# A change to a kernel

A Trainium2 kernel in raw Bass. Each change is traced through the code before it is run; then its result is given, and at the end why.

## The inputs

The reference program's inputs, by name, type and shape:

~~~text
x: float32 [2, 1024, 256]
cond_1024: float32 [2, 256]
L0_cond_gate_w: float32 [768, 4]
L0_cond_gate_b: float32 [4]
L0_cond_time_w: float32 [256, 8]
L0_cond_time_b: float32 [8]
L0_cond_ew1: float32 [4, 256, 1024]
L0_cond_eb1: float32 [4, 1024]
L0_cond_ew2: float32 [4, 1024, 256]
L0_cond_eb2: float32 [4, 256]
L0_cond_sw1: float32 [256, 1024]
L0_cond_sb1: float32 [1024]
L0_cond_sw2: float32 [1024, 256]
L0_cond_sb2: float32 [256]
L1_cond_W_z: float32 [256, 256]
L1_cond_U_z: float32 [256, 256]
L1_cond_C_z: float32 [256, 256]
L1_cond_b_z: float32 [256]
L1_cond_W_r: float32 [256, 256]
L1_cond_U_r: float32 [256, 256]
L1_cond_C_r: float32 [256, 256]
L1_cond_b_r: float32 [256]
L1_cond_W: float32 [256, 256]
L1_cond_U: float32 [256, 256]
L1_cond_C: float32 [256, 256]
L1_cond_b: float32 [256]
~~~

## The kernel

This version passes the check below. Parts that the changes do not touch are left out, as marked.

~~~python
from contextlib import ExitStack
import numpy as np
import concourse.bass as bass
from concourse import mybir
ALU = mybir.AluOpType
ACT = mybir.ActivationFunctionType
AX = mybir.AxisListType
F32 = mybir.dt.float32
F16 = mybir.dt.float16
BF16 = mybir.dt.bfloat16
I32 = mybir.dt.int32
P = 128
GATES = 3
R, Z, C = range(GATES)
STEPS = 16
GAIN = 2.0 ** 12
FP16_MAX = 65504.0
ROUND = 2 * STEPS
LEAD = 9
FILL = 40
def moe_gru_kernel(nc, x, cond, gate_w, gate_b, time_w, time_b, ew1, eb1, ew2, eb2, sw1, sb1, sw2, sb2,
                   w_z, u_z, c_z, b_z, w_r, u_r, c_r, b_r, w_h, u_h, c_h, b_h, branch_mask, out):
    B, T, D = x.shape
    E, _, H = ew1.shape
    BR = E + 1
    KC = D // P
    TC = P
    CH = T // TC
    COLS = TC * B
    HALF = COLS // 2
    BODIES = TC // STEPS
    HT = H // P
    SC = STEPS * B
    ST = KC * B
    THIRD = T // 3
# ... lines 36 to 40 left out
    UP, DOWN = "up", "down"
# ... lines 42 to 46 left out
    FFN_UNITS = {}
    for t in range(STEPS):
        for window in range(2):
# ... lines 50 to 52 left out
    GELU_STEPS = {t + window: e for (t, window), some in FFN_UNITS.items()
# ... lines 54 to 56 left out
    TAIL_PRODUCTS = {w: (p,) for w, p in zip(windows, products)}
    pieces = [(g, m, b) for g in range(GATES) for m in range(KC) for b in range(B)]
    TAIL_PIECES = {t: [] for t in (6, 7, 8, 9, 10, 11, 12, 13)}
# ... lines 60 to 62 left out
    ROWS = ROW_COND + B * KC
    ctx = ExitStack()
    with ctx:
        def sb(name, shape, dt=F32):
            return ctx.enter_context(nc.sbuf_tensor(name, shape, dt))
        def pb(name):
            return ctx.enter_context(nc.psum_tensor(name, [P, 512], F32))
        def sem(name):
            return ctx.enter_context(nc.semaphore(name))
# ... lines 72 to 94 left out
        h_hist = sb("h_hist", [P, ROUND, 2 * ST])
# ... lines 96 to 99 left out
        ident16 = sb("ident16", [P, P], BF16)
# ... lines 101 to 119 left out
        before = sb("before", [B, E, E])
        rank = sb("rank", [B, E])
        picked = sb("picked", [B, BR])
        spread = sb("spread", [B, BR, B])
        p_parts = sb("p_parts", [P, 2, KC, FILL], F16)
        h_parts = sb("h_parts", [P, 2, FILL // B, 2 * ST], F16)
        HI, LO = range(2)
        tanh_out = sb("tanh_out", [P, 2, ST])
        cand = sb("cand", [P, 2 * ST])
        blend = sb("blend", [P, 2 * ST])
        st = sb("st", [P, 2, ST])
        body_mark = sb("body_mark", [P, 1])
        PP, HH = range(2)
        gate_ps = [pb("r_ps"), pb("z_ps"), pb("c_ps")]
        up_ps = [pb("up0_ps"), pb("up1_ps")]
        y_ps = pb("y_ps")
        xp_ps = [pb("xp0_ps"), pb("xp1_ps")]
        rows_ps = xp_ps[1]
        h_now = h_hist[:, :, :].rearrange("p s (e two) -> p s e two", two=2)[:, :, :, 1]
        c_now = cand[:, :].rearrange("p (e two) -> p e two", two=2)[:, :, 1]
        blend_v = blend[:, :].rearrange("p (e two) -> p e two", two=2)
        gain = lambda g: 2.0 * GAIN if g == C else GAIN
        gate_v = [g[:, 0:KC * SC].rearrange("p (m s b) -> p m s b", m=KC, b=B) for g in gate_ps]
# ... lines 143 to 188 left out
        preact = sem("preact")
        act_done = sem("act_done")
        part_ready = sem("part_ready")
        state = sem("state")
# ... lines 193 to 195 left out
        turned = sem("turned")
        turned_copied = sem("turned_copied")
        out_written = sem("out_written")
        PARTS_STEP, STATE_STEP = 4, 5
        block = ctx.enter_context(nc.Block())
        def scale_tile(engine, c, e, half=None):
            at, width = (0, COLS) if half is None else (half * HALF, HALF)
            cols = hidden[:, e % 2, at:at + width]
            if e in (1, 2):
                w = gate_scale[:, e - 1, bass.ds(c * COLS + at, width)]
            else:
                cols = cols.rearrange("p (t b) -> p t b", b=B)
                w = expert_w[:, e, :].unsqueeze(1).broadcast_to([P, width // B, B])
            engine.tensor_tensor(cols, cols, w, ALU.mult).then_inc(scaled, 2 if half is None else 1)
        @block.sync
        def _(sp):
            for i in range(CH // 2):
                for b in range(B):
                    sp.dma_start(x_rows[:, 2 * i:2 * i + 2, b, :],
                                 x[b, 2 * i * P:(2 * i + 2) * P, :].rearrange("(c p) d -> p c d", p=P)
                                 ).then_inc(x_in[i], 16)
            sp.sem_inc(up_done, BR)
            sp.sem_inc(down_done, BR)
            sp.sem_inc(out_written, 2 * 16)
            def load_tile(c, j):
                units = c * (BODIES * BR) + j * BR
                for e in range(BR):
                    w1 = ew1[e, :, :] if e < E else sw1
                    w2 = ew2[e, :, :] if e < E else sw2
                    sp.wait_ge(up_done, units + (e + 1))
                    sp.dma_start(up_w[:, e, :, :],
                                 w1.rearrange("(k p) n -> p k n", p=P)[:, :, bass.ds(j * P, P)]
                                 ).then_inc(up_in[e], 16)
                    sp.wait_ge(down_done, units + (e + 1))
                    sp.dma_start(down_w[:, e, :], w2[bass.ds(j * P, P), :]).then_inc(down_in[e], 16)
            def store_body(n):
                sp.wait_ge(turned_copied, n + 2)
                for b in range(B):
                    sp.dma_start(out[b, bass.ds(n * STEPS, STEPS), :], out_rows[b:SC:B, :]
                                 ).then_inc(out_written, 16)
            lag = LEAD + 2
            for g in range(GATES):
                sp.dma_start(cf[:, g, :, :], c_in[g].rearrange("(k p) n -> p k n", p=P)).then_inc(cond_mats_in, 16)
            load_tile(0, 0)
            for g in range(GATES):
                for to, source in ((uf, u_in[g]), (wx, w_in[g])):
                    sp.dma_start(to[:, g, :, :], source.rearrange("(k p) n -> p k n", p=P)).then_inc(mats_in, 16)
            with sp.Fori(1, BODIES) as j:
                load_tile(0, j)
            assert lag // BODIES == 1
            with sp.Fori(0, lag % BODIES) as j:
                load_tile(lag // BODIES, j)
            with sp.Fori(lag % BODIES, BODIES) as j:
                load_tile(lag // BODIES, j)
                store_body(j + (lag // BODIES * BODIES - lag))
            with sp.Fori(lag // BODIES + 1, CH) as c:
                with sp.Fori(0, BODIES) as j:
                    load_tile(c, j)
                    store_body(c * BODIES + j - lag)
            with sp.Fori(CH * BODIES - lag, CH * BODIES) as n:
                store_body(n)
            sp.wait_ge(out_written, (CH * BODIES + 1) * 2 * 16)
# ... lines 258 to 272 left out
            def wait_apart(semaphore, value):
                pool.wait_ge(semaphore, value)
                pool.sem_inc(pool_passed, 1)
# ... lines 276 to 291 left out
            def add_body(c, j, first):
                n = c * BODIES + j
                wait_apart(body_h, n + 1)
                for k in range(KC):
                    pool.tensor_scalar(h_true[:, k, :].rearrange("p (s b) -> p s b", b=B),
                                       h_now[:, first:first + STEPS, k * B:(k + 1) * B],
                                       h_unscale[:, :], None, ALU.mult).then_inc(h_unscaled, 1)
                wait_apart(h_unscaled, KC * (n + 3))
                wait_apart(turned, n + 1)
                pool.tensor_tensor(out_feat[:, :, :], h_true[:, :, :],
                                   feat[:, :, bass.ds(c * COLS + j * SC, SC)], ALU.add
                                   ).then_inc(body_added, 1)
            def scale_tiles(c, j):
                for e in range(E):
                    wait_apart(gelu_done, (c * BODIES + j) * (2 * BR) + (2 * e + 3))
                    scale_tile(pool, c, e)
# ... lines 308 to 325 left out
            def body(c, j, first, ffn):
                split(c, j + 1)
                if ffn:
                    scale_tiles(c + 1, j + 1)
                add_body(c, j, first)
            def bodies(c, ffn):
                with pool.Fori(0, BODIES - 2, 2) as j:
                    body(c, j, 0, ffn)
                    body(c, j + 1, STEPS, ffn)
                body(c, BODIES - 2, 0, ffn)
# ... lines 336 to 346 left out
        def _(act):
# ... lines 348 to 375 left out
            def bias1(c, j):
                act.wait_ge(gelu_done, (c * BODIES + j) * (2 * BR) + 1)
                act.sem_inc(act_passed, 1)
                src = small_cols[:, 0:BR * HT].rearrange("p (e t) -> p e t", e=BR)
                act.activation(bias1_now[:, :].unsqueeze(2), src[:, :, bass.ds(j, 1)], ACT.Identity
                               ).then_inc(bias1_ready, 1)
            def gelu_ready(c, j, e):
                units = (c * BODIES + j) * BR
                if e == 0:
                    act.wait_ge(bias1_ready, c * BODIES + j + 1)
                act.wait_ge(up_done, units + (BR + e + 1))
                if e != 1:
                    act.wait_ge(down_done, units + (BR if e == 0 else BR + e - 1))
            def gelu(e, half=None):
                cols = slice(0, COLS) if half is None else slice(half * HALF, (half + 1) * HALF)
                act.activation(hidden[:, e % 2, cols], up_ps[e % 2][:, cols], ACT.Gelu_apprx_tanh,
                               bias=bias1_now[:, e:e + 1]).then_inc(gelu_done, 2 if half is None else 1)
            def gate_tanh(t, g, first):
                act.wait_ge(preact, (first + t) * GATES + g + 1)
                act.activation((c_now if g == C else tanh_out[:, g, :]).rearrange("p (m b) -> p m b", b=B),
                               gate_v[g][:, :, t, :], ACT.Tanh,
                               scale=0.5 / GAIN).then_inc(act_done, 1)
            def input_part(c, g, m, b):
                if m == 0 and b == 0:
                    act.wait_ge(xp_done, c * GATES + (g + 1))
                    if g == 0:
                        act.wait_ge(split_ready, c * BODIES + 1)
                act.activation(
                    xpart[:, g * KC + m, :].rearrange("p (t b) -> p t b", b=B)[:, :, b],
                    xp_ps[g % 2][:, m * COLS:(m + 1) * COLS].rearrange("p (t b) -> p t b", b=B)[:, :, b],
                    ACT.Identity, bias=gate_bias[:, g, m, b:b + 1], scale=gain(g)).then_inc(xp_ready, 1)
            def copy_rows(n):
                act.wait_ge(out_written, n * (2 * 16))
                act.wait_ge(turned, n + 1)
                act.activation(out_rows[:, :], rows_ps[0:SC, 0:D], ACT.Copy).then_inc(turned_copied, 1)
            def gru_body(c, j, first, ffn=None, tail=None):
                for t in range(STEPS):
                    for g in range(GATES):
                        gate_tanh(t, g, first)
                    if ffn and t == 0:
                        bias1(*ffn)
                    if ffn and t in GELU_STEPS:
                        gelu_ready(*ffn, GELU_STEPS[t])
                        gelu(GELU_STEPS[t])
                    if t == 5:
                        copy_rows(c * BODIES + j)
                    if tail is not None:
                        for piece in TAIL_PIECES.get(t, ()):
                            input_part(tail, *piece)
                if first > 0:
                    act.drain()
                    act.sem_inc(preact, -ROUND * GATES)
            def feed_forward(c, j):
                bias1(c, j)
                for e in range(BR):
                    gelu_ready(c, j, e)
                    for half in range(2):
                        gelu(e, half)
            feed_forward(0, 0)
            with act.Fori(1, BODIES) as j:
                feed_forward(0, j)
            act.wait_ge(gbias_made, 1)
            for pieces in TAIL_PIECES.values():
                for piece in pieces:
                    input_part(0, *piece)
            feed_forward(1, 0)
            with act.Fori(0, CH - 2) as c:
                with act.Fori(0, BODIES - 2, 2) as j:
                    gru_body(c, j, 0, ffn=(c + 1, j + 1))
                    gru_body(c, j + 1, STEPS, ffn=(c + 1, j + 2))
                gru_body(c, BODIES - 2, 0, ffn=(c + 1, BODIES - 1))
                gru_body(c, BODIES - 1, STEPS, ffn=(c + 2, 0), tail=c + 1)
            with act.Fori(0, BODIES - 2, 2) as j:
                gru_body(CH - 2, j, 0, ffn=(CH - 1, j + 1))
                gru_body(CH - 2, j + 1, STEPS, ffn=(CH - 1, j + 2))
            gru_body(CH - 2, BODIES - 2, 0, ffn=(CH - 1, BODIES - 1))
            gru_body(CH - 2, BODIES - 1, STEPS, tail=CH - 1)
            with act.Fori(0, BODIES, 2) as j:
                gru_body(CH - 1, j, 0)
                gru_body(CH - 1, j + 1, STEPS)
            copy_rows(CH * BODIES)
        @block.vector
        def _(dve):
            chain = [0]
            def link(ins):
                chain[0] += 1
                ins.then_inc(setup_chain, 1)
                dve.wait_ge(setup_chain, chain[0])
            dve.memset(before[:, :, :], 0.0)
            dve.memset(p_parts[:, :, :, :], 0.0)
            dve.memset(h_parts[:, :, :, :], 0.0).then_inc(part_ready, PARTS_STEP)
            dve.memset(h_hist[:, :, :], 0.0)
            dve.sem_inc(h_unscaled, 2 * KC)
            dve.memset(cand[:, :], 0.0)
            dve.memset(blend[:, :], 0.0)
            link(dve.memset(picked[:, :], 1.0))
            dve.memset(st[:, :, :], 0.0).then_inc(state, STATE_STEP)
            for e in range(1, E):
                dve.memset(before[:, e, 0:e], 1.0)
            link(dve.memset(gate_scale[:, :, :], 0.0))
            def make_rows(lo, hi):
                return dve.tensor_tensor(
                    branch_rows[:, lo * B:hi * B].rearrange("e (t b) -> e t b", b=B),
                    mask_rows[:, lo:hi].unsqueeze(2).broadcast_to([BR, hi - lo, B]),
                    branch_w[:, :].unsqueeze(1).broadcast_to([BR, hi - lo, B]), ALU.mult)
# ... lines 481 to 565 left out
            def residual(c, quarter):
                if quarter == 0:
                    dve.wait_ge(down_done, (c + 1) * (BODIES * BR) + BR)
                k, half = divmod(quarter, 2)
                here = feat[:, k, bass.ds(c * COLS + half * HALF, HALF)]
                at = k * COLS + half * HALF
                dve.tensor_tensor(here, y_ps[:, at:at + HALF], here, ALU.add).then_inc(feat_ready, 1)
            def gru_body(c, j, first, ffn=None, tail=None):
                n = c * BODIES + j
                for t in range(STEPS):
                    gate0 = (first + t) * GATES
                    s0 = (first + t + 1) * STATE_STEP
                    sq = lambda ap: ap.rearrange("p (m b) -> p m b", b=B)
                    tr, tz = sq(tanh_out[:, R, :]), tanh_out[:, Z, :]
                    prev = sq(h_now[:, (first + t - 1) % ROUND, :])
                    p = lambda i: p_parts[:, i, :, 0:B]
                    dve.wait_ge(act_done, gate0 + 1)
                    dve.wait_ge(state, s0 - 1)
                    dve.scalar_tensor_tensor(p(HI), tr, 1.0, prev, ALU.add, ALU.mult).then_inc(part_ready, 1)
                    dve.scalar_tensor_tensor(sq(st[:, PP, :]), tr, 1.0, prev, ALU.add, ALU.mult).then_inc(state, 1)
                    dve.wait_ge(state, s0 + 1)
                    dve.tensor_tensor(p(LO), sq(st[:, PP, :]), p(HI), ALU.subtract).then_inc(part_ready, 1)
                    dve.wait_ge(act_done, gate0 + 2)
                    dve.tensor_scalar(blend_v[:, :, 0], tz, 1.0, half_s[:, :], ALU.add, ALU.mult).then_inc(state, 1)
                    dve.scalar_tensor_tensor(blend_v[:, :, 1], tz, 1.0, st[:, HH, :], ALU.subtract, ALU.mult
                                             ).then_inc(state, 1)
                    dve.wait_ge(act_done, gate0 + 3)
                    dve.wait_ge(state, s0 + 3)
                    if t == 0:
                        dve.wait_ge(h_unscaled, KC * (n + 1))
                    dve.tensor_tensor_scan(h_parts[:, HI, 0, :], cand[:, :], blend[:, :], 0.0, ALU.mult, ALU.add
                                           ).then_inc(part_ready, 1)
                    dve.tensor_tensor_scan(h_hist[:, first + t, :], cand[:, :], blend[:, :], 0.0, ALU.mult, ALU.add
                                           ).then_inc(state, 1)
                    dve.wait_ge(state, s0 + 4)
                    dve.tensor_tensor(h_parts[:, LO, 0, :], h_hist[:, first + t, :], h_parts[:, HI, 0, :],
                                      ALU.subtract).then_inc(part_ready, 1)
                    dve.tensor_scalar(st[:, HH, :], h_now[:, first + t, :], -0.5, None, ALU.mult).then_inc(state, 1)
                    if t == STEPS - 1:
                        dve.memset(body_mark[:, :], 0.0).then_inc(body_h, 1)
                    if tail is not None:
                        for quarter in ((0,), (1,), (2, 3))[t] if t < 3 else ():
                            residual(tail, quarter)
                if first > 0:
                    dve.drain()
                    dve.sem_inc(act_done, -ROUND * GATES)
                    dve.sem_inc(state, -ROUND * STATE_STEP)
            def feed_forward(c, j):
                for e in range(E):
                    for half in range(2):
                        dve.wait_ge(gelu_done, (c * BODIES + j) * (2 * BR) + (2 * e + half + 2))
                        scale_tile(dve, c, e, half)
            with dve.Fori(0, BODIES) as j:
                feed_forward(0, j)
            for quarter in range(4):
                residual(0, quarter)
            make_rows(TC, T).then_inc(rows_made, 1)
            feed_forward(1, 0)
            with dve.Fori(0, CH - 2) as c:
                with dve.Fori(0, BODIES - 2, 2) as j:
                    gru_body(c, j, 0, ffn=(c + 1, j + 1))
                    gru_body(c, j + 1, STEPS, ffn=(c + 1, j + 2))
                gru_body(c, BODIES - 2, 0, ffn=(c + 1, BODIES - 1))
                gru_body(c, BODIES - 1, STEPS, ffn=(c + 2, 0), tail=c + 1)
            with dve.Fori(0, BODIES - 2, 2) as j:
                gru_body(CH - 2, j, 0, ffn=(CH - 1, j + 1))
                gru_body(CH - 2, j + 1, STEPS, ffn=(CH - 1, j + 2))
            gru_body(CH - 2, BODIES - 2, 0, ffn=(CH - 1, BODIES - 1))
            gru_body(CH - 2, BODIES - 1, STEPS, tail=CH - 1)
            with dve.Fori(0, BODIES, 2) as j:
                gru_body(CH - 1, j, 0)
                gru_body(CH - 1, j + 1, STEPS)
        @block.tensor
        def _(pe):
            mm = pe.matmul
# ... lines 641 to 689 left out
            def output_bias(c):
                for m in range(KC):
                    mm(y_ps[:, m * COLS:(m + 1) * COLS], bias2_rows[:, m * P:(m + 1) * P],
                       branch_rows[:, bass.ds(c * COLS, COLS)],
                       start=(m == 0), stop=False, skip_group_check=True)
            def chunk_columns(c):
                flat = feat[:, :, :].rearrange("p k n -> p (k n)")
                cols = {}
                for k in range(KC):
                    for half in range(2):
                        at = k * (T * B) + half * HALF + c * COLS
                        at = at if isinstance(at, int) else pe.snap(at)
                        cols[k, half] = flat[:, bass.ds(at, HALF)]
                        if half == 0:
                            cols[k, None] = flat[:, bass.ds(at, COLS)]
                return cols
            def up_ready(c, j, e):
                n = c * BODIES + j
                pe.wait_ge(up_in[e], (n + 1) * 16)
                if e != 1:
                    pe.wait_ge(gelu_done, n * (2 * BR) + (1 if e == 0 else 2 * e - 1))
            def up(cols, e, k, half=None):
                at, width = (0, COLS) if half is None else (half * HALF, HALF)
                last = mm(up_ps[e % 2][:, at:at + width], up_w[:, e, k, :],
                          cols[k, half],
                          start=(k == 0 and at == 0), stop=(k == KC - 1), skip_group_check=True)
                if k == KC - 1 and half != 0:
                    last.then_inc(up_done, 1)
            def down_ready(c, j, e):
                n = c * BODIES + j
                pe.wait_ge(down_in[e], (n + 1) * 16)
                if e < E:
                    pe.wait_ge(scaled, n * (2 * E) + (2 * e + 2))
                else:
                    pe.wait_ge(gelu_done, (n + 1) * (2 * BR) + 1)
            def down(e, m, half=None):
                at, width = (0, COLS) if half is None else (half * HALF, HALF)
                last = mm(y_ps[:, m * COLS + at:m * COLS + at + width], down_w[:, e, m * P:(m + 1) * P],
                          hidden[:, e % 2, at:at + width],
                          start=False, stop=(m == KC - 1), skip_group_check=True)
                if m == KC - 1 and half != 0:
                    last.then_inc(down_done, 1)
            def gate_input(c, cols, g, m, k):
                if m == 0 and k == 0:
                    if g == 0:
                        pe.wait_ge(feat_ready, (c + 1) * 4)
                    else:
                        pe.wait_ge(xp_ready, c * (GATES * KC * B) + (g - 1) * (KC * B) + 1)
                last = mm(xp_ps[g % 2][:, m * COLS:(m + 1) * COLS], wx[:, g, k, m * P:(m + 1) * P],
                          cols[k, None], start=(m == 0 and k == 0),
                          stop=(k == KC - 1), skip_group_check=True)
                if m == KC - 1 and k == KC - 1:
                    last.then_inc(xp_done, 1)
            def turn_body(n):
                pe.wait_ge(body_added, n + 1)
                for k in range(KC):
                    last = pe.transpose(rows_ps[0:SC, k * P:(k + 1) * P], out_feat[:, k, :], ident[:, :])
                last.then_inc(turned, 1)
            def inject(g, last_of_body):
                for i in range(3):
                    last = mm(gate_ps[g][:, 0:KC * SC], ident16[:, :],
                              xsplit[:, i, g * KC:(g + 1) * KC, :].rearrange("p k n -> p (k n)"),
                              start=(i == 0), stop=(i == 2), skip_group_check=True)
                if last_of_body:
                    last.then_inc(injected, 1)
            def recur(g, t, part, i, weights, stop=False):
                for m in range(KC):
                    for k in range(KC):
                        moving = (p_parts[:, i, k, :] if part is p_parts else
                                  h_parts[:, i, :, (2 * k) * B + 1:(2 * k + 2) * B:2])
                        for at, w in enumerate(weights):
                            last = mm(gate_ps[g][:, m * SC + t * B:m * SC + t * B + FILL],
                                      w[:, g, k, m * P:(m + 1) * P], moving, start=False,
                                      stop=stop and k == KC - 1 and at == len(weights) - 1,
                                      skip_group_check=True)
                return last
            BOTH, HIGH = (u_high, u_mid), (u_high,)
            def gap_work(c, j, t, window, cols, ffn, tail, tail_cols):
                if t == 1 and window == 1:
                    turn_body(c * BODIES + j)
                if tail is not None and t == 3 and window == 0 and ffn:
                    pe.wait_ge(feat_ready, (tail + 1) * 4)
                    output_bias(tail + 1)
                if ffn:
                    if t == 0 and window == 0:
                        up_ready(*ffn, 0)
                    for kind, e, unit in FFN_UNITS[t, window]:
                        if kind == UP:
                            up(cols, e, unit % 2, unit // 2)
                        else:
                            down(e, unit % 2, unit // 2)
                    for kind, e, unit in FFN_UNITS.get((t + window, 1 - window), ()):
                        if unit == 0:
                            (up_ready if kind == UP else down_ready)(*ffn, e)
                if tail is not None:
                    for product in TAIL_PRODUCTS.get((t, window), ()):
                        gate_input(tail, tail_cols, *product)
            def gru_body(c, j, first, cols, ffn=None, tail=None, tail_cols=None, last=False):
                n = c * BODIES + j
                for t in range(STEPS):
                    before_n = (first + t) * PARTS_STEP
                    pe.wait_ge(part_ready, before_n + 3)
                    recur(R, t, h_parts, HI, BOTH)
                    pe.wait_ge(part_ready, before_n + 4)
                    recur(R, t, h_parts, LO, HIGH, stop=True).then_inc(preact, 1)
                    if t == 0:
                        inject(Z, False)
                        inject(C, True)
                    recur(Z, t, h_parts, HI, BOTH)
                    recur(Z, t, h_parts, LO, HIGH, stop=True).then_inc(preact, 1)
                    gap_work(c, j, t, 0, cols, ffn, tail, tail_cols)
                    pe.wait_ge(part_ready, before_n + 5)
                    recur(C, t, p_parts, HI, BOTH)
                    pe.wait_ge(part_ready, before_n + 6)
                    recur(C, t, p_parts, LO, HIGH, stop=True).then_inc(preact, 1)
                    gap_work(c, j, t, 1, cols, ffn, tail, tail_cols)
                    if t == STEPS - 1 and not last:
                        pe.wait_ge(split_ready, n + 3)
                        inject(R, False)
                if first > 0 and not last:
                    pe.drain()
                    pe.sem_inc(part_ready, -ROUND * PARTS_STEP)
            def feed_forward(c, j, cols):
                for e in range(BR + 1):
                    if e < BR:
                        up_ready(c, j, e)
                        for k in range(KC):
                            up(cols, e, k)
                    if e > 0:
                        down_ready(c, j, e - 1)
                        for m in range(KC):
                            down(e - 1, m)
            pe.wait_ge(scales_made, 1)
            output_bias(0)
            with pe.Fori(0, BODIES) as j:
                feed_forward(0, j, chunk_columns(0))
            pe.wait_ge(feat_ready, 4)
            pe.wait_ge(mats_in, 16 * 2 * GATES)
# ... lines 828 to 834 left out
            pe.wait_ge(gbias_made, 1)
            pe.wait_ge(split_ready, 2)
            inject(R, False)
            with pe.Fori(0, CH - 2) as c:
                cols = chunk_columns(c + 1)
                with pe.Fori(0, BODIES - 2, 2) as j:
                    gru_body(c, j, 0, cols, ffn=(c + 1, j + 1))
                    gru_body(c, j + 1, STEPS, cols, ffn=(c + 1, j + 2))
                gru_body(c, BODIES - 2, 0, cols, ffn=(c + 1, BODIES - 1))
                gru_body(c, BODIES - 1, STEPS, chunk_columns(c + 2), ffn=(c + 2, 0), tail=c + 1, tail_cols=cols)
            cols = chunk_columns(CH - 1)
            with pe.Fori(0, BODIES - 2, 2) as j:
                gru_body(CH - 2, j, 0, cols, ffn=(CH - 1, j + 1))
                gru_body(CH - 2, j + 1, STEPS, cols, ffn=(CH - 1, j + 2))
            gru_body(CH - 2, BODIES - 2, 0, cols, ffn=(CH - 1, BODIES - 1))
            gru_body(CH - 2, BODIES - 1, STEPS, None, tail=CH - 1, tail_cols=cols)
            with pe.Fori(0, BODIES - 2, 2) as j:
                gru_body(CH - 1, j, 0, None)
                gru_body(CH - 1, j + 1, STEPS, None)
            gru_body(CH - 1, BODIES - 2, 0, None)
            gru_body(CH - 1, BODIES - 1, STEPS, None, last=True)
            turn_body(CH * BODIES)
_INS = ['x', 'cond_1024', 'L0_cond_gate_w', 'L0_cond_gate_b', 'L0_cond_time_w', 'L0_cond_time_b',
        'L0_cond_ew1', 'L0_cond_eb1', 'L0_cond_ew2', 'L0_cond_eb2', 'L0_cond_sw1', 'L0_cond_sb1',
# ... lines 859 to 861 left out
def kernel(**inputs):
# ... lines 863 to 872 left out
    args = [nc.dram_tensor(name, a.shape, mybir.dt.from_np(a.dtype), kind="ExternalInput").ap()
            for name, a in arrays.items()]
    out = nc.dram_tensor("out", (b, t, d), F32, kind="ExternalOutput").ap()
# ... lines 876 to 879 left out
~~~

## The check

Each version is built for the chip and then run in the instruction-level simulator with its race detector on. The run must end, and the outputs must be finite and agree with the reference within bounds. A version can fail by a data race, a semaphore race, a deadlock, NaN or inf, wrong values, a read of memory that it has not written, or a refusal by the build. The simulator fills memory that was never written with NaN and refuses most reads of bytes that still belong to an earlier tile.

## Change 1, to the kernel above

~~~diff
--- before.py
+++ after.py
@@ -18,6 +18,8 @@
 ROUND = 2 * STEPS
 LEAD = 9
 FILL = 40
+H_FILL = 20
+IDLE_FILL = (256, 512)
 def moe_gru_kernel(nc, x, cond, gate_w, gate_b, time_w, time_b, ew1, eb1, ew2, eb2, sw1, sb1, sw2, sb2,
                    w_z, u_z, c_z, b_z, w_r, u_r, c_r, b_r, w_h, u_h, c_h, b_h, branch_mask, out):
     B, T, D = x.shape
@@ -122,21 +124,25 @@
         picked = sb("picked", [B, BR])
         spread = sb("spread", [B, BR, B])
         p_parts = sb("p_parts", [P, 2, KC, FILL], F16)
+        keep_warm = sb("keep_warm", [P, max(IDLE_FILL)], BF16)
         h_parts = sb("h_parts", [P, 2, FILL // B, 2 * ST], F16)
         HI, LO = range(2)
-        tanh_out = sb("tanh_out", [P, 2, ST])
-        cand = sb("cand", [P, 2 * ST])
         blend = sb("blend", [P, 2 * ST])
-        st = sb("st", [P, 2, ST])
+        half_h = sb("half_h", [P, ST])
         body_mark = sb("body_mark", [P, 1])
-        PP, HH = range(2)
         gate_ps = [pb("r_ps"), pb("z_ps"), pb("c_ps")]
         up_ps = [pb("up0_ps"), pb("up1_ps")]
         y_ps = pb("y_ps")
         xp_ps = [pb("xp0_ps"), pb("xp1_ps")]
         rows_ps = xp_ps[1]
+        AT = 256
+        tanh_r, tanh_z = gate_ps[R][:, AT:AT + ST], gate_ps[Z][:, AT:AT + ST]
+        cand = gate_ps[C][:, AT:AT + 2 * ST]
+        product = gate_ps[R][:, AT + ST:AT + 2 * ST]
+        h_fresh = gate_ps[C][:, AT + 2 * ST:AT + 4 * ST]
         h_now = h_hist[:, :, :].rearrange("p s (e two) -> p s e two", two=2)[:, :, :, 1]
-        c_now = cand[:, :].rearrange("p (e two) -> p e two", two=2)[:, :, 1]
+        h_fresh_v = h_fresh.rearrange("p (e two) -> p e two", two=2)[:, :, 1]
+        c_now = cand.rearrange("p (e two) -> p e two", two=2)[:, :, 1]
         blend_v = blend[:, :].rearrange("p (e two) -> p e two", two=2)
         gain = lambda g: 2.0 * GAIN if g == C else GAIN
         gate_v = [g[:, 0:KC * SC].rearrange("p (m s b) -> p m s b", m=KC, b=B) for g in gate_ps]
@@ -196,8 +202,14 @@
         turned = sem("turned")
         turned_copied = sem("turned_copied")
         out_written = sem("out_written")
-        PARTS_STEP, STATE_STEP = 4, 5
+        PARTS_STEP, STATE_STEP = 4, 6
         block = ctx.enter_context(nc.Block())
+        def ffn_tile(n):
+            tile = n + BODIES + 1
+            return divmod(tile, BODIES) if tile < CH * BODIES else None
+        def tail_chunk(n):
+            c, j = divmod(n, BODIES)
+            return c + 1 if j == BODIES - 1 and c < CH - 1 else None
         def scale_tile(engine, c, e, half=None):
             at, width = (0, COLS) if half is None else (half * HALF, HALF)
             cols = hidden[:, e % 2, at:at + width]
@@ -392,7 +404,7 @@
                                bias=bias1_now[:, e:e + 1]).then_inc(gelu_done, 2 if half is None else 1)
             def gate_tanh(t, g, first):
                 act.wait_ge(preact, (first + t) * GATES + g + 1)
-                act.activation((c_now if g == C else tanh_out[:, g, :]).rearrange("p (m b) -> p m b", b=B),
+                act.activation((c_now, tanh_r, tanh_z)[(g + 1) % GATES].rearrange("p (m b) -> p m b", b=B),
                                gate_v[g][:, :, t, :], ACT.Tanh,
                                scale=0.5 / GAIN).then_inc(act_done, 1)
             def input_part(c, g, m, b):
@@ -408,23 +420,20 @@
                 act.wait_ge(out_written, n * (2 * 16))
                 act.wait_ge(turned, n + 1)
                 act.activation(out_rows[:, :], rows_ps[0:SC, 0:D], ACT.Copy).then_inc(turned_copied, 1)
-            def gru_body(c, j, first, ffn=None, tail=None):
+            def gru_body(n, ffn, tail):
                 for t in range(STEPS):
                     for g in range(GATES):
-                        gate_tanh(t, g, first)
+                        gate_tanh(t, g, n * STEPS)
                     if ffn and t == 0:
                         bias1(*ffn)
                     if ffn and t in GELU_STEPS:
                         gelu_ready(*ffn, GELU_STEPS[t])
                         gelu(GELU_STEPS[t])
                     if t == 5:
-                        copy_rows(c * BODIES + j)
+                        copy_rows(n)
                     if tail is not None:
                         for piece in TAIL_PIECES.get(t, ()):
                             input_part(tail, *piece)
-                if first > 0:
-                    act.drain()
-                    act.sem_inc(preact, -ROUND * GATES)
             def feed_forward(c, j):
                 bias1(c, j)
                 for e in range(BR):
@@ -432,27 +441,15 @@
                     for half in range(2):
                         gelu(e, half)
             feed_forward(0, 0)
-            with act.Fori(1, BODIES) as j:
+            for j in range(1, BODIES):
                 feed_forward(0, j)
             act.wait_ge(gbias_made, 1)
             for pieces in TAIL_PIECES.values():
                 for piece in pieces:
                     input_part(0, *piece)
             feed_forward(1, 0)
-            with act.Fori(0, CH - 2) as c:
-                with act.Fori(0, BODIES - 2, 2) as j:
-                    gru_body(c, j, 0, ffn=(c + 1, j + 1))
-                    gru_body(c, j + 1, STEPS, ffn=(c + 1, j + 2))
-                gru_body(c, BODIES - 2, 0, ffn=(c + 1, BODIES - 1))
-                gru_body(c, BODIES - 1, STEPS, ffn=(c + 2, 0), tail=c + 1)
-            with act.Fori(0, BODIES - 2, 2) as j:
-                gru_body(CH - 2, j, 0, ffn=(CH - 1, j + 1))
-                gru_body(CH - 2, j + 1, STEPS, ffn=(CH - 1, j + 2))
-            gru_body(CH - 2, BODIES - 2, 0, ffn=(CH - 1, BODIES - 1))
-            gru_body(CH - 2, BODIES - 1, STEPS, tail=CH - 1)
-            with act.Fori(0, BODIES, 2) as j:
-                gru_body(CH - 1, j, 0)
-                gru_body(CH - 1, j + 1, STEPS)
+            for n in range(CH * BODIES):
+                gru_body(n, ffn_tile(n), tail_chunk(n))
             copy_rows(CH * BODIES)
         @block.vector
         def _(dve):
@@ -462,14 +459,15 @@
                 ins.then_inc(setup_chain, 1)
                 dve.wait_ge(setup_chain, chain[0])
             dve.memset(before[:, :, :], 0.0)
+            dve.memset(keep_warm[:, :], 1.0)
             dve.memset(p_parts[:, :, :, :], 0.0)
             dve.memset(h_parts[:, :, :, :], 0.0).then_inc(part_ready, PARTS_STEP)
             dve.memset(h_hist[:, :, :], 0.0)
             dve.sem_inc(h_unscaled, 2 * KC)
-            dve.memset(cand[:, :], 0.0)
+            dve.memset(cand, 0.0)
             dve.memset(blend[:, :], 0.0)
             link(dve.memset(picked[:, :], 1.0))
-            dve.memset(st[:, :, :], 0.0).then_inc(state, STATE_STEP)
+            dve.memset(half_h[:, :], 0.0).then_inc(state, STATE_STEP)
             for e in range(1, E):
                 dve.memset(before[:, e, 0:e], 1.0)
             link(dve.memset(gate_scale[:, :, :], 0.0))
@@ -570,71 +568,57 @@
                 here = feat[:, k, bass.ds(c * COLS + half * HALF, HALF)]
                 at = k * COLS + half * HALF
                 dve.tensor_tensor(here, y_ps[:, at:at + HALF], here, ALU.add).then_inc(feat_ready, 1)
-            def gru_body(c, j, first, ffn=None, tail=None):
-                n = c * BODIES + j
+            def gru_body(n, tail):
+                first = n * STEPS
                 for t in range(STEPS):
                     gate0 = (first + t) * GATES
                     s0 = (first + t + 1) * STATE_STEP
                     sq = lambda ap: ap.rearrange("p (m b) -> p m b", b=B)
-                    tr, tz = sq(tanh_out[:, R, :]), tanh_out[:, Z, :]
+                    tr, tz = sq(tanh_r), tanh_z
                     prev = sq(h_now[:, (first + t - 1) % ROUND, :])
                     p = lambda i: p_parts[:, i, :, 0:B]
                     dve.wait_ge(act_done, gate0 + 1)
                     dve.wait_ge(state, s0 - 1)
                     dve.scalar_tensor_tensor(p(HI), tr, 1.0, prev, ALU.add, ALU.mult).then_inc(part_ready, 1)
-                    dve.scalar_tensor_tensor(sq(st[:, PP, :]), tr, 1.0, prev, ALU.add, ALU.mult).then_inc(state, 1)
+                    dve.scalar_tensor_tensor(sq(product), tr, 1.0, prev, ALU.add, ALU.mult).then_inc(state, 1)
                     dve.wait_ge(state, s0 + 1)
-                    dve.tensor_tensor(p(LO), sq(st[:, PP, :]), p(HI), ALU.subtract).then_inc(part_ready, 1)
+                    dve.tensor_tensor(p(LO), sq(product), p(HI), ALU.subtract).then_inc(part_ready, 1)
                     dve.wait_ge(act_done, gate0 + 2)
                     dve.tensor_scalar(blend_v[:, :, 0], tz, 1.0, half_s[:, :], ALU.add, ALU.mult).then_inc(state, 1)
-                    dve.scalar_tensor_tensor(blend_v[:, :, 1], tz, 1.0, st[:, HH, :], ALU.subtract, ALU.mult
+                    dve.scalar_tensor_tensor(blend_v[:, :, 1], tz, 1.0, half_h[:, :], ALU.subtract, ALU.mult
                                              ).then_inc(state, 1)
                     dve.wait_ge(act_done, gate0 + 3)
                     dve.wait_ge(state, s0 + 3)
                     if t == 0:
                         dve.wait_ge(h_unscaled, KC * (n + 1))
-                    dve.tensor_tensor_scan(h_parts[:, HI, 0, :], cand[:, :], blend[:, :], 0.0, ALU.mult, ALU.add
+                    dve.tensor_tensor_scan(h_parts[:, HI, 0, :], cand, blend[:, :], 0.0, ALU.mult, ALU.add
                                            ).then_inc(part_ready, 1)
-                    dve.tensor_tensor_scan(h_hist[:, first + t, :], cand[:, :], blend[:, :], 0.0, ALU.mult, ALU.add
+                    dve.tensor_tensor_scan(h_fresh, cand, blend[:, :], 0.0, ALU.mult, ALU.add
+                                           ).then_inc(state, 1)
+                    dve.tensor_tensor_scan(h_hist[:, (first + t) % ROUND, :], cand, blend[:, :], 0.0, ALU.mult, ALU.add
                                            ).then_inc(state, 1)
                     dve.wait_ge(state, s0 + 4)
-                    dve.tensor_tensor(h_parts[:, LO, 0, :], h_hist[:, first + t, :], h_parts[:, HI, 0, :],
+                    dve.tensor_tensor(h_parts[:, LO, 0, :], h_fresh, h_parts[:, HI, 0, :],
                                       ALU.subtract).then_inc(part_ready, 1)
-                    dve.tensor_scalar(st[:, HH, :], h_now[:, first + t, :], -0.5, None, ALU.mult).then_inc(state, 1)
+                    dve.tensor_scalar(half_h[:, :], h_fresh_v, -0.5, None, ALU.mult).then_inc(state, 1)
                     if t == STEPS - 1:
                         dve.memset(body_mark[:, :], 0.0).then_inc(body_h, 1)
                     if tail is not None:
                         for quarter in ((0,), (1,), (2, 3))[t] if t < 3 else ():
                             residual(tail, quarter)
-                if first > 0:
-                    dve.drain()
-                    dve.sem_inc(act_done, -ROUND * GATES)
-                    dve.sem_inc(state, -ROUND * STATE_STEP)
             def feed_forward(c, j):
                 for e in range(E):
                     for half in range(2):
                         dve.wait_ge(gelu_done, (c * BODIES + j) * (2 * BR) + (2 * e + half + 2))
                         scale_tile(dve, c, e, half)
-            with dve.Fori(0, BODIES) as j:
+            for j in range(BODIES):
                 feed_forward(0, j)
             for quarter in range(4):
                 residual(0, quarter)
             make_rows(TC, T).then_inc(rows_made, 1)
             feed_forward(1, 0)
-            with dve.Fori(0, CH - 2) as c:
-                with dve.Fori(0, BODIES - 2, 2) as j:
-                    gru_body(c, j, 0, ffn=(c + 1, j + 1))
-                    gru_body(c, j + 1, STEPS, ffn=(c + 1, j + 2))
-                gru_body(c, BODIES - 2, 0, ffn=(c + 1, BODIES - 1))
-                gru_body(c, BODIES - 1, STEPS, ffn=(c + 2, 0), tail=c + 1)
-            with dve.Fori(0, BODIES - 2, 2) as j:
-                gru_body(CH - 2, j, 0, ffn=(CH - 1, j + 1))
-                gru_body(CH - 2, j + 1, STEPS, ffn=(CH - 1, j + 2))
-            gru_body(CH - 2, BODIES - 2, 0, ffn=(CH - 1, BODIES - 1))
-            gru_body(CH - 2, BODIES - 1, STEPS, tail=CH - 1)
-            with dve.Fori(0, BODIES, 2) as j:
-                gru_body(CH - 1, j, 0)
-                gru_body(CH - 1, j + 1, STEPS)
+            for n in range(CH * BODIES):
+                gru_body(n, tail_chunk(n))
         @block.tensor
         def _(pe):
             mm = pe.matmul
@@ -698,7 +682,6 @@
                 for k in range(KC):
                     for half in range(2):
                         at = k * (T * B) + half * HALF + c * COLS
-                        at = at if isinstance(at, int) else pe.snap(at)
                         cols[k, half] = flat[:, bass.ds(at, HALF)]
                         if half == 0:
                             cols[k, None] = flat[:, bass.ds(at, COLS)]
@@ -752,21 +735,22 @@
                               start=(i == 0), stop=(i == 2), skip_group_check=True)
                 if last_of_body:
                     last.then_inc(injected, 1)
-            def recur(g, t, part, i, weights, stop=False):
-                for m in range(KC):
-                    for k in range(KC):
-                        moving = (p_parts[:, i, k, :] if part is p_parts else
-                                  h_parts[:, i, :, (2 * k) * B + 1:(2 * k + 2) * B:2])
-                        for at, w in enumerate(weights):
-                            last = mm(gate_ps[g][:, m * SC + t * B:m * SC + t * B + FILL],
-                                      w[:, g, k, m * P:(m + 1) * P], moving, start=False,
-                                      stop=stop and k == KC - 1 and at == len(weights) - 1,
-                                      skip_group_check=True)
+            TILES = [(m, k) for m in range(KC) for k in range(KC)]
+            def recur(g, t, part, i, weights, tile, stop=False):
+                m, k = tile
+                width = FILL if part is p_parts else H_FILL
+                moving = (p_parts[:, i, k, :] if part is p_parts else
+                          h_parts[:, i, 0:H_FILL // B, (2 * k) * B + 1:(2 * k + 2) * B:2])
+                for at, w in enumerate(weights):
+                    last = mm(gate_ps[g][:, m * SC + t * B:m * SC + t * B + width],
+                              w[:, g, k, m * P:(m + 1) * P], moving, start=False,
+                              stop=stop and k == KC - 1 and at == len(weights) - 1,
+                              skip_group_check=True)
                 return last
             BOTH, HIGH = (u_high, u_mid), (u_high,)
-            def gap_work(c, j, t, window, cols, ffn, tail, tail_cols):
+            def gap_work(n, t, window, cols, ffn, tail, tail_cols):
                 if t == 1 and window == 1:
-                    turn_body(c * BODIES + j)
+                    turn_body(n)
                 if tail is not None and t == 3 and window == 0 and ffn:
                     pe.wait_ge(feat_ready, (tail + 1) * 4)
                     output_bias(tail + 1)
@@ -784,31 +768,46 @@
                 if tail is not None:
                     for product in TAIL_PRODUCTS.get((t, window), ()):
                         gate_input(tail, tail_cols, *product)
-            def gru_body(c, j, first, cols, ffn=None, tail=None, tail_cols=None, last=False):
-                n = c * BODIES + j
+                if not ffn and tail is None:
+                    for _ in range(1 + window):
+                        mm(up_ps[0][:, 0:IDLE_FILL[window]], ident16[:, :], keep_warm[:, 0:IDLE_FILL[window]],
+                           start=True, stop=True, skip_group_check=True)
+            def gru_body(n, ffn, tail, last):
+                cols = chunk_columns(ffn[0]) if ffn else None
+                tail_cols = chunk_columns(tail) if tail is not None else None
                 for t in range(STEPS):
-                    before_n = (first + t) * PARTS_STEP
+                    before_n = (n * STEPS + t) * PARTS_STEP
                     pe.wait_ge(part_ready, before_n + 3)
-                    recur(R, t, h_parts, HI, BOTH)
-                    pe.wait_ge(part_ready, before_n + 4)
-                    recur(R, t, h_parts, LO, HIGH, stop=True).then_inc(preact, 1)
+                    for tile in TILES:
+                        recur(R, t, h_parts, HI, BOTH, tile)
                     if t == 0:
                         inject(Z, False)
+                    early = 1 if t == 0 else 3
+                    for tile in TILES[:early]:
+                        recur(Z, t, h_parts, HI, BOTH, tile)
+                    pe.wait_ge(part_ready, before_n + 4)
+                    for tile in TILES:
+                        last_mm = recur(R, t, h_parts, LO, HIGH, tile, stop=True)
+                    last_mm.then_inc(preact, 1)
+                    for tile in TILES[early:]:
+                        recur(Z, t, h_parts, HI, BOTH, tile)
+                    for tile in TILES:
+                        last_mm = recur(Z, t, h_parts, LO, HIGH, tile, stop=True)
+                    last_mm.then_inc(preact, 1)
+                    if t == 0:
                         inject(C, True)
-                    recur(Z, t, h_parts, HI, BOTH)
-                    recur(Z, t, h_parts, LO, HIGH, stop=True).then_inc(preact, 1)
-                    gap_work(c, j, t, 0, cols, ffn, tail, tail_cols)
+                    gap_work(n, t, 0, cols, ffn, tail, tail_cols)
                     pe.wait_ge(part_ready, before_n + 5)
-                    recur(C, t, p_parts, HI, BOTH)
+                    for tile in TILES:
+                        recur(C, t, p_parts, HI, BOTH, tile)
                     pe.wait_ge(part_ready, before_n + 6)
-                    recur(C, t, p_parts, LO, HIGH, stop=True).then_inc(preact, 1)
-                    gap_work(c, j, t, 1, cols, ffn, tail, tail_cols)
+                    for tile in TILES:
+                        last_mm = recur(C, t, p_parts, LO, HIGH, tile, stop=True)
+                    last_mm.then_inc(preact, 1)
+                    gap_work(n, t, 1, cols, ffn, tail, tail_cols)
                     if t == STEPS - 1 and not last:
                         pe.wait_ge(split_ready, n + 3)
                         inject(R, False)
-                if first > 0 and not last:
-                    pe.drain()
-                    pe.sem_inc(part_ready, -ROUND * PARTS_STEP)
             def feed_forward(c, j, cols):
                 for e in range(BR + 1):
                     if e < BR:
@@ -821,7 +820,7 @@
                             down(e - 1, m)
             pe.wait_ge(scales_made, 1)
             output_bias(0)
-            with pe.Fori(0, BODIES) as j:
+            for j in range(BODIES):
                 feed_forward(0, j, chunk_columns(0))
             pe.wait_ge(feat_ready, 4)
             pe.wait_ge(mats_in, 16 * 2 * GATES)
@@ -835,24 +834,8 @@
             pe.wait_ge(gbias_made, 1)
             pe.wait_ge(split_ready, 2)
             inject(R, False)
-            with pe.Fori(0, CH - 2) as c:
-                cols = chunk_columns(c + 1)
-                with pe.Fori(0, BODIES - 2, 2) as j:
-                    gru_body(c, j, 0, cols, ffn=(c + 1, j + 1))
-                    gru_body(c, j + 1, STEPS, cols, ffn=(c + 1, j + 2))
-                gru_body(c, BODIES - 2, 0, cols, ffn=(c + 1, BODIES - 1))
-                gru_body(c, BODIES - 1, STEPS, chunk_columns(c + 2), ffn=(c + 2, 0), tail=c + 1, tail_cols=cols)
-            cols = chunk_columns(CH - 1)
-            with pe.Fori(0, BODIES - 2, 2) as j:
-                gru_body(CH - 2, j, 0, cols, ffn=(CH - 1, j + 1))
-                gru_body(CH - 2, j + 1, STEPS, cols, ffn=(CH - 1, j + 2))
-            gru_body(CH - 2, BODIES - 2, 0, cols, ffn=(CH - 1, BODIES - 1))
-            gru_body(CH - 2, BODIES - 1, STEPS, None, tail=CH - 1, tail_cols=cols)
-            with pe.Fori(0, BODIES - 2, 2) as j:
-                gru_body(CH - 1, j, 0, None)
-                gru_body(CH - 1, j + 1, STEPS, None)
-            gru_body(CH - 1, BODIES - 2, 0, None)
-            gru_body(CH - 1, BODIES - 1, STEPS, None, last=True)
+            for n in range(CH * BODIES):
+                gru_body(n, ffn_tile(n), tail_chunk(n), n == CH * BODIES - 1)
             turn_body(CH * BODIES)
 _INS = ['x', 'cond_1024', 'L0_cond_gate_w', 'L0_cond_gate_b', 'L0_cond_time_w', 'L0_cond_time_b',
         'L0_cond_ew1', 'L0_cond_eb1', 'L0_cond_ew2', 'L0_cond_eb2', 'L0_cond_sw1', 'L0_cond_sb1',
~~~

### Trace

1. The diff, hunk by hunk.
- Constants `H_FILL = 20`, `IDLE_FILL = (256, 512)`.
- New SBUF `keep_warm` (1 KiB per partition) and `half_h`. `tanh_out`, `cand` and `st` leave SBUF. `tanh_r`, `product` go to the R bank, `tanh_z` to the Z bank, `cand`, `h_fresh` to the C bank, from column 256.
- `STATE_STEP` 5 to 6; `ffn_tile`, `tail_chunk` added.
- ACT: tanh destinations; loops unrolled; `preact` no longer reset.
- DVE: memsets, step body with one more scan, `(first + t) % ROUND`; loops unrolled; `act_done` and `state` resets removed.
- PE: `recur` per tile with narrower h products, `inject(C, True)` moved behind Z, idle matmuls into `up_ps[0]`, loops unrolled, `part_ready` reset removed.

2. Geometry. `(CH * BODIES + 1) * 2 * 16` with one 16 per batch gives B = 2. TC = 128 and STEPS = 16 give BODIES = 8, COLS = 256, SC = 32. Two m-blocks of 256 columns fill the 512-column `y_ps`, and `sl // 2`-style units use two k, so KC = 2 and ST = 4. R bank: `tanh_r` 256..259, `product` 260..263. C bank: `cand` 256..263, `h_fresh` 264..271. Matmul columns reach at most 32 + 30 + 40 = 102. No byte overlaps.

3. Do the tanh results land in the right place? `(c_now, tanh_r, tanh_z)[(g + 1) % GATES]`: g=0 gives index 1, g=1 index 2, g=2 index 0. Correct.

4. Operand legality. The Trainium skill's PSUM page allows a VectorE instruction one PSUM tensor input, and 4-byte writes. p(HI): `tr` PSUM, `prev` SBUF. p(LO): `product` PSUM, `p(HI)` SBUF. Blend: `tz` PSUM, `half_h` SBUF. Scans: `cand` PSUM, `blend` SBUF. Low part: `h_fresh` PSUM, `h_parts` SBUF. All PSUM outputs are F32. Legal.

5. First writes. Even columns of `cand` must be zero: `dve.memset(cand, 0.0)` writes them, odd ones come from ACT. `inject(C)` with `start=True` clears the bank's written-bits, not data, and no printed matmul reaches column 256, so the zeros stay. The setup matmuls and their banks are left out, so nothing is concluded about them. `h_fresh` is fully written by its scan before each read. `keep_warm` is set in the DVE prologue, long before the last eight bodies; the later `feat_ready` waits on PE order it.

6. `state` values. Initial 6. Step 0 has s0 = 6: product 7, blends 8 and 9, `h_fresh` 10, `h_hist` 11, `half_h` 12. Waits: s0-1 = 5, s0+1 = 7, s0+3 = 9, s0+4 = 10. Step 1: s0 = 12, so `state >= 11` means `h_hist` of step 0 has landed before `prev` reads it; `state >= 13` before the blends covers `half_h`. At step 16, s0 = 102 and 96 + 6 = 102 are reached without a reset. All increments come from DVE in program order, so no wait has two possible suppliers.

7. `wait_ge(state, s0 + 4)` no longer covers the `h_hist` scan. Does Pool read the last slot too early through `body_h`? The `body_mark` memset follows that scan by two more VectorE operations in the strict FIFO queue. The PSUM page gives FIFO for VectorE, while the Vector page warns of stale same-engine reads; here the reader is Pool, behind a later instruction's completion. The prologue has the same shape: the `p_parts` memset has no increment and PE reads its zero columns after the increment of the following `h_parts` memset. The order is accepted on that basis.

8. `part_ready`: initial 4; each step adds p HI 5, p LO 6, h HI 7, h LO 8. PE at step 1 has `before_n` = 4 and waits 7, 8, 9, 10. The last step of a body has `before_n` = (16n+15)*4; nothing resets it and the next body continues with n*64. `preact` and `act_done` likewise use `first = n * STEPS`. Last trip consistent.

9. R bank sharing. Step t's DVE accesses are p HI, `product`, and p LO. PE's next R write is after part_ready 7, reached only after p LO. `inject(R, False)` comes after the wait for p LO of that same step. ACT's tanh R precedes all of them by `act_done`. Ordered.

10. Z bank. The blends are counted by `state` s0+3 before the h HI scan, and `inject(Z)` and early Z tiles follow that scan's increment. Ordered.

11. C bank. ACT's next write of `c_now` follows `preact` after p LO of the next step, itself after `state >= s0-1`, so both later scans have read `cand`. `recur(C...)` waits +5, and that p HI stands behind `half_h` in the DVE queue. What of `inject(C, True)` at t = 0 of body n ≥ 1? Its latest wait is `before_n + 4`, the h LO increment. The next DVE instruction, `dve.tensor_scalar(half_h[:, :], h_fresh_v, ...)`, still reads columns 265..271 of the C bank. No semaphore orders it with the inject.

12. How near is that? The bytes differ: the inject writes columns 0..63. Between the +4 wait and the inject, PE runs four R LO matmuls, six Z HI matmuls (three remaining tiles, two weights) and four Z LO matmuls, with their weight loads. `half_h` covers four elements and follows h LO directly. The skill's bank rule concerns accesses at the same time; fourteen matmuls lie ahead, several hundred nanoseconds against one short VectorE operation. The distance, not a wait, keeps them apart. A checker that asks for order by whole bank would report it.

13. Unrolling. `ffn_tile(n)`: n + 9, for c=0, j=0 gives (1,1); j=7 gives (2,0); n = 8*CH-9 gives None, as before. `tail_chunk` gives c+1 at j=7 for c < CH-1. `chunk_columns(tail)` equals the former `tail_cols`.

14. Idle matmuls run only when `not ffn and tail is None`, the last eight bodies. The final ACT read of `up_ps[0]` was covered by `gelu_done` in `down_ready` for e = E. 512 F32 columns fit one bank. No conflict.

15. `H_FILL`: `h_parts[:, i, 0:10, ...]` with two columns gives 20, matching the output width. The dropped columns only added zeros. Values unchanged; `inject(C)` still precedes every `recur(C...)`.

16. Weighing. No certain fault on printed lines; counts, operands and first writes hold. The riskiest access is the `half_h` read of the C bank against `inject(C, True)`; bytes are disjoint and the move behind Z's products separates them in time, so passing is the likelier forecast, with a bank conflict as the main alternative and the left-out setup next.

Verdict before the run: it passes the check (chance of passing: 60 in 100).

### Result

The version failed with a data race.

~~~text
PsumBankConflict: PSUM bank conflict (core 0): PE WRITE(c_ps) and the earlier DVE READ(c_ps) both use PSUM bank 2, partitions 0-31, and nothing orders them: the earlier instruction is DVE instruction #301 and engine PE is only synchronized with DVE instructions through #300.
Prior Instruction I-9417 : DVE TensorScalarPtr out=[dt.float32@half_h_set:[[4, 128], [1, 4]]] in=[dt.float32@c_ps_set+265:[[512, 128], [2, 4]], -0.5] op0=AluOpType.mult reverse0=False op1=AluOpType.bypass reverse1=False apply_transpose=False is_tensor_scalar_addr=False is_scalar_tensor_tensor=False is_tensor_tensor_scan=False negate_second_output=False  update:S[state]++1
Current Instruction I-27915 :  PE Matmult out=[dt.float32@c_ps_set:[[512, 128], [1, 64]]] in=[dt.bfloat16@xsplit_set+128:[[576, 128], [1, 64]], dt.bfloat16@ident16_set:[[128, 128], [1, 128]]] start_tensor_calc=True stop_tensor_calc=False tile_size=(128, 128) tile_position=(0, 0) 
~~~

## Trying a fix

Step 11 found this pair: DVE #301 is the `half_h` read at `c_ps` column 265, the PE write is `inject(C, True)`, and #300 is h LO. Step 12's distance orders nothing. A PE wait on `half_h`'s `state` count keeps the inject's new place.

~~~diff
--- before.py
+++ after.py
@@ -796,4 +796,5 @@
                     last_mm.then_inc(preact, 1)
                     if t == 0:
+                        pe.wait_ge(state, (n * STEPS + 1) * STATE_STEP)
                         inject(C, True)
                     gap_work(n, t, 0, cols, ffn, tail, tail_cols)
~~~

Before body n the state count is (16n + 1) * 6 exactly when the previous `half_h` lands; for n = 0 the prologue memset supplies 6. The next product's increment comes behind it in the DVE queue, so the wait stays sound, and `half_h` needs nothing further from PE, so no deadlock. Other printed bank pairs are ordered by `part_ready` or `preact`. The remaining risk lies in later bodies, the idle matmuls and the left-out lines. Chance of passing: 85 in 100.

The patched version passed the check.

The run confirms that the added wait orders the pair and that no further fault stops the check; the patched version was not run on a chip. It cures the fault, keeps `inject(C, True)` behind Z's products and gives up only its freedom to overlap `half_h`. "ordered by `part_ready` or `preact`" is too narrow: `act_done` orders ACT's tanh writes before VectorE's reads.

## Why change 1 failed

The Trainium skill's PSUM page decides it: guard by bank × quadrant, not by address. It says that simultaneous access raises `PSUM_COLLISION` and mostly gives a colliding reader wrong data. Whether the two overlap in time on a chip is not run. Before the change `cand`, `st` and `h_hist` were in SBUF, so VectorE's step work did not touch the C bank.

The trace in hindsight. Step 12 went wrong after step 11 had found the exact pair. It answered "The distance, not a wait, keeps them apart" and let an estimate of time stand in for an order. Its count of fourteen is right, but a count of PE instructions does not make PE wait for VectorE. It even wrote that a checker asking for order by whole bank "would report it".

Step 16 still wrote "No certain fault on printed lines", which is false, and took disjoint bytes as relief, which the PSUM page's rule denies. The printed lines were enough: they hold no wait for this pair, and the check runs with the race detector on. The patched version needed one wait and no change to the layout or the order of the matmuls.

Two small slips: step 2 quotes "`sl // 2`-style units"; the printed code has `unit % 2` and `unit // 2`. KC = 2 and ST = 4 still agree with the message. In step 8 the body after body n begins at (n + 1)*64, not at n*64; the counts are not affected.

To carry over. When a change moves scratch data into a PSUM bank that TensorE also writes, check that semaphores order every two accesses, reads included, that different engines among TensorE, VectorE and ScalarE make to the same bank and 32-partition quadrant. Disjoint columns or intervening matmuls are not an order.
